# A change to a kernel

A Trainium2 kernel in raw Bass. Each change is traced through the code before it is run; then its result is given, and at the end why.

## The inputs

From the reference program:

~~~python
kernel_name = 'mk_gnn_preln_d4_gnn_r32_650ca6'
~~~

The reference program's inputs, by name, type and shape:

~~~text
x: float32 [3125, 128]
src: int32 [100000]
dst: int32 [100000]
L0_gnn_W1: float32 [128, 256]
L0_gnn_b1: float32 [256]
L0_gnn_W2: float32 [256, 128]
L0_gnn_b2: float32 [128]
L0_gnn_eps: float32 []
L1_gnn_W1: float32 [128, 128]
L1_gnn_b1: float32 [128]
L1_gnn_W2: float32 [128, 128]
L1_gnn_b2: float32 [128]
L2_gnn_W1: float32 [4, 128, 128]
L2_gnn_b1: float32 [4, 128]
L2_gnn_W2: float32 [4, 128, 128]
L2_gnn_b2: float32 [4, 128]
L2_gnn_gamma: float32 [4, 128]
L2_gnn_beta: float32 [4, 128]
L3_gnn_l1_w: float32 [3, 128, 128]
L3_gnn_l1_b: float32 [3, 128]
L3_gnn_bn_gamma: float32 [384]
L3_gnn_bn_beta: float32 [384]
L3_gnn_l2_w: float32 [3, 384, 128]
L3_gnn_l2_b: float32 [3, 128]
L3_gnn_fp_w: float32 [384, 128]
L3_gnn_fp_b: float32 [128]
~~~

## The kernel

This version passes the check below. Parts that the changes do not touch are left out, as marked.

~~~python
from contextlib import ExitStack
import concourse.bass as bass
from concourse import mybir
F32 = mybir.dt.float32
BF16 = mybir.dt.bfloat16
F16 = mybir.dt.float16
I32 = mybir.dt.int32
ALU = mybir.AluOpType
ACT = mybir.ActivationFunctionType
AX = mybir.AxisListType
P = 128
CH = 128
GC = 2
GE = GC * CH
WINS = (7, 11, 17, 21)
WIN = max(WINS)
HG = 7
RING = 7
GW = 20
# ... lines 20 to 23 left out
        self.eng, self.sem, self.n, self.off = eng, sem, 0, 0
# ... lines 25 to 27 left out
    def sync(self):
        self.eng.wait_ge(self.sem, self.off + self.n)
# ... lines 30 to 38 left out
def build(nc, a, out):
    N, D = a["x"].shape
    E = a["src"].shape[0]
    assert D == P
    PN = divisor(N, P)
    NT = N // PN
# ... lines 45 to 48 left out
    G = -(-E // GE)
    G = -(-G // (2 * HG)) * 2 * HG
    assert G > E // GE
    QG = divisor(G, P)
    KR = G // QG
    NCH = G * GC
    STEPS = G // (2 * HG)
    NTP = NT + NT % 2
    assert KR == len(WINS) and QG % (2 * HG) == 0
    RESTS = [w - 1 for w in WINS]
# ... lines 59 to 69 stand in the diff
    GWN = -(-N // GW)
    assert GWN * GW <= AW and NT * GW <= 512
    FULL = E // GE
    HC = HG * GC
    assert (2 * HC) % RING == 0 and HC >= RING + HG and HC % 2 == 0 and NCH % 2 == 0
    LAYERS = a["L2_gnn_W1"].shape[0]
    FW = P + 2
    X0 = P
    LOW = 2048.0
# ... lines 79 to 87 left out
    for _, n in reversed(SPANS):
# ... lines 89 to 91 left out
    TURN = ((0, 8, "act"), (8, 8, "dve"), (16, 8, "act"), (24, 1, "dve"))
    assert NT == 25
    ctx = ExitStack()
    with ctx:
        def sb(name, shape, dt):
            return ctx.enter_context(nc.sbuf_tensor(name, shape, dt))
        def sem(name):
            return ctx.enter_context(nc.semaphore(name))
        def dram(name, shape, dt):
            return nc.dram_tensor(name, shape, dt).ap()
        RW = KR * GE
        OHW = -(-KWP // 64) * 64
        IOW = sum(KWS[:3]) + P
        SRW = max(RW, HC * P // 2)
        FTW = (STEPS + 1) * 16
        ADJ = sb("ADJ", [P, NT, AW], BF16)
# ... lines 108 to 113 left out
        WB = sb("WB", [P, max(4 * P + 6 * NT, 3 * P + 18 * NT)], F32)
        EXPD = WB[:, 4 * P + 6 * NT + 2:5 * P + 6 * NT + 2]
        STATS = WB[:, 3 * P:3 * P + 18 * NT].rearrange("p (q t c) -> p q t c", q=3, c=6)
        LNS = WB[:, 4 * P:4 * P + 6 * NT].rearrange("p (t c) -> p t c", c=6)
        BB = sb("BB", [P, P], F32)
        IDF = sb("IDF", [P, P], F32)
        IDB = sb("IDB", [P, P], BF16)
        WL1 = sb("WL1", [P, 3, P], F32)
        INV = sb("INV", [P, P], F32)
        STW = sb("STW", [P, 4 * P], F32)
        ST = STW[:, 0:2 * FW].rearrange("p (k f) -> p k f", k=2)
        SFG = sb("SFG", [P, 4, P], F32)
        SF, SG = SFG[:, 0:2, :], SFG[:, 2:4, :]
        HID = SFG[:, :, :].rearrange("p q n -> p (q n)")
        SMW = 11 * NT + 27
        SM = sb("SM", [P, SMW], F32)
        FL = sb("FL", [P, 4], I32)
# ... lines 131 to 136 left out
        LOT = sb("LOT", [P, P], BF16)
        LOX = WL1[:, 1, :].bitcast(BF16)[:, 0:P]
        PS = ctx.enter_context(nc.psum_tensor("PS", [P, 8, 512], F32))
# ... lines 140 to 148 left out
        SDV = small(NT)
        RS = small(NT)
        NBI = small(NT)
        MX = small(NT)
        SE = small(NT)
        TMP = small(NT)
# ... lines 155 to 168 left out
        ONEB = small(1).bitcast(BF16)[:, 0:1]
# ... lines 170 to 175 left out
        IOK = [XRf[:, c0:c0 + KWS[0] // 2].bitcast(F16),
# ... lines 177 to 184 left out
        FT = XRf[:, c0:c0 + FTW].bitcast(I32)
        dst_f, src_f, til_f, key_f = (HPf[:, k * RW:(k + 1) * RW] for k in range(4))
        iota_i = HPf[:, 0:IOW].bitcast(I32)
        OHK = [HPb[:, k * OHW:k * OHW + OHW] for k in range(RING)]
        c0 = RING * OHW
        OHP = [HPb[:, c0 + k * HC * P:c0 + (k + 1) * HC * P].rearrange("p (n c) -> p n c", c=HC) for k in range(2)]
# ... lines 191 to 195 left out
        KT, PT, KGT = (Zf[:, k * NCH:(k + 1) * NCH] for k in range(3))
        PTH = Zf[:, 3 * NCH:3 * NCH + (NCH + HC) // 2].bitcast(F16)
        iota_z = Zf[:, 3 * NCH + (NCH + HC) // 2:NT * P].bitcast(I32)
        iota_g = KT[:, 0:GW * NT].bitcast(I32)
        XT0 = (N - 1) // 2 * 2 - 2 * P
        XS = ADJ[:, :, XT0:XT0 + 2 * P].bitcast(F32)
        z0 = -(-(3 * NCH + (NCH + HC) // 2) // 4) * 4
        PIECES = [Zf[:, NCH + t * P:NCH + (t + 1) * P] for t in range(12)] + \
            [Zf[:, z0 + t * P:z0 + (t + 1) * P] for t in range(3)] + \
            [XRf[:, t * P:(t + 1) * P] for t in range(8)] + [XRf[:, 15 * P:16 * P], HPf[:, NT * FW + 822:NT * FW + 822 + P]]
        assert NCH + 12 * P <= 3 * NCH and z0 + 3 * P <= NT * P and 8 * P <= RW and RW + HC * P // 2 <= 15 * P
        assert len(PIECES) == NT and 2 * (NT * FW + 822) >= c0 + KWS[3] and NT * FW + 822 + P <= HPf.shape[1]
        PIECES = [v.bitcast(F16).rearrange("p (q f) -> p q f", q=2) for v in PIECES]
        XRES = [XRf[:, j * P:(j + 1) * P] for j in range(NT)]
# ... lines 210 to 216 stand in the diff
        ROWP = HPf[:, NT * FW:NT * FW + PIECE]
        JUNK = HPb[:, 2 * (NT * FW + PIECE):2 * (NT * FW + PIECE) + PIECE]
        ABSW, HOPB = WL1[:, 0, :], WL1[:, 2, :]
        GAT, LOS = (HPf[:, NT * FW + k * 4 * P:NT * FW + (k + 1) * 4 * P] for k in range(2))
# ... lines 221 to 227 stand in the diff
        deg_d, flag_d = dram("deg_d", [NT, N], BF16), dram("flag_d", [NT], F32)
        di_d, s1_d = (dram(n, [N], F32) for n in ("di_d", "s1_d"))
# ... lines 230 to 236 stand in the diff
        s_dve0, s_dve1, s_act1, s_pool0 = (sem(n) for n in ("s_dve0", "s_dve1", "s_act1", "s_pool0"))
        s_rowt, s_rowc = sem("s_rowt"), sem("s_rowc")
        s_frow, s_fsum = (sem("s_f%d" % k) for k in range(2))
        s_flag, s_flag2 = sem("s_flag"), sem("s_flag2")
        s_oh = sem("s_oh")
        s_ohx = sem("s_ohx")
        s_mv = sem("s_mv")
        s_add = sem("s_add")
        s_bline = sem("s_bline")
        s_goh, s_gox, s_gline, s_glo, s_gpool = (sem("s_g" + n) for n in ("oh", "ox", "line", "lo", "pool"))
        s_lox, s_lom, s_lod, s_loc = (sem("s_lo" + n) for n in "xmdc")
        s_lol = [sem(f"s_lol{k}") for k in range(2)]
        s_adj = sem("s_adj")
        PHASES = {"L0": "zt ez d1 rg d2 z ex dg", "L1a": "d1 rg d2 z", "L1b": "lo tr x", "L2": "d1 rg d2 z",
                  "L3a": "d1 tr z y ht tt he d0 y0", "L3b": "lo y", "L3c": "lo tr x z", "L3d": ""}
        ev = {p: {n: sem(f"{p}_{n}") for n in ("agg red hi hp " + more).split()}
# ... lines 253 to 255 left out
        s_ln = [[sem(f"ln{k}_{m}") for m in range((3, 3, 5, 4)[k])] for k in range(4)]
        s_soft, s_sc = sem("s_soft"), [sem(f"s_sc{m}") for m in range(3)]
        s_bn = {n: sem("bn_" + n) for n in ("var", "sd", "ab", "rel", "tr", "w")}
        s_wt = sem("s_wt")
        s_at = {n: sem("at_" + n) for n in ("tr", "act", "dve")}
        s_y, s_yl0, s_vw, s_vt, s_vc, s_vm, s_vv, s_vr, s_vq, s_vd = (sem("s_v%d" % k) for k in range(10))
        s_yl = [s_yl0] + [sem(f"s_yl{k}") for k in range(1, 4)]
        s_null, s_xg = sem("s_null"), sem("s_xg")
        s_q1b, s_y0 = sem("s_q1b"), sem("s_y0")
# ... lines 265 to 270 stand in the diff
        def col(v):
            return v.rearrange("(p o) -> p o", o=1)
        def bcast(v, n=P):
            return v.rearrange("(o n) -> o n", o=1).broadcast_to([n, v.shape[0]])
# ... lines 275 to 281 left out
        def program(role, e):
            pe, act, dve, pool, sp = (role == r for r in ("pe", "act", "dve", "pool", "sp"))
            n_in = 2 * (sum(1 for k in range(KR) if FULL - k * QG > 0) + (1 if E % GE else 0))
            if sp:
                e.wait_ge(s_pad, 2)
# ... lines 287 to 298 left out
            if act:
# ... lines 300 to 309 left out
                e.dma_start(B_L0[:, :], a["L0_gnn_b1"].rearrange("(k p) -> p k", p=P),
                            allow_slow_non_contiguous=True).then_inc(s_w, 16)
                for q, n in enumerate(("b1", "b2", "gamma", "beta")):
                    e.dma_start(B_L2[:, q, :], a["L2_gnn_" + n].rearrange("l p -> p l"),
                                allow_slow_non_contiguous=True).then_inc(s_w, 16)
# ... lines 315 to 318 left out
            if pool:
# ... lines 320 to 340 left out
                e.sem_inc(s_const, 1)
                e.wait_ge(s_rowt, 6)
                half = NT // 2 + 1
# ... lines 344 to 352 left out
                line(e.tensor_copy(IOK[3][:, 0:NTP], iota_z[:, 0:NTP]))
                line.sync()
                e.sem_inc(s_const, 1)
            if dve:
                line = Line(e, s_dve0)
# ... lines 358 to 363 stand in the diff
                e.wait_ge(s_w1, 48)
                far = (E + 1.0) ** 0.5 * P ** 0.5
                absw = SG[:, 1, :]
                absolute(e, line, absw, WL1[:, 0])
# ... lines 368 to 422 left out
                line.sync()
                for k in range(KR):
                    line(e.tensor_scalar(t3[:, k, :], t3[:, k, :], ST[:, 0, k:k + 1], None, ALU.add))
                line.sync()
# ... lines 427 to 442 stand in the diff
                dense = float(DENSE)
# ... lines 444 to 450 stand in the diff
                line(e.memset(FT[0:1, 8 + 16 * STEPS:8 + 16 * STEPS + HG], 0))
                line(e.memset(SG[0:QG, 0, :], 0.0))
                line(e.memset(SG[0:QG, 1, :], 0.0))
                cmp3 = src_i[0:QG, :].bitcast(F32).rearrange("p (k e) -> p k e", k=KR)
                line(e.tensor_tensor(cmp3[:, :, 0:GE - 1], d[:, :, 0:GE - 1], d[:, :, 1:GE], ALU.is_gt))
                line.sync()
                first, mid = d[:, :, 0], d[:, :, CH]
# ... lines 458 to 465 left out
                for k in range(KR):
                    line(e.tensor_scalar(flags[:, k, 2:3], w[0][:, k:k + 1], float(RESTS[k]), None, ALU.is_gt))
                for c, v in ((1, first), (2, mid)):
                    line(e.scalar_tensor_tensor(out=w[c], in0=v, scalar=dense, in1=w[c],
                                                op0=ALU.is_ge, op1=ALU.mult))
                    line.sync()
# ... lines 472 to 478 stand in the diff
                line.sync()
                e.sem_inc(s_frow, 1)
                line(e.tensor_copy(IOC, IOP.rearrange("p (n o) -> p n o", o=1).broadcast_to([P, P, HC])))
                e.wait_ge(s_fsum, 1)
                line(e.tensor_scalar(FL[0:1, 0:1], P3[0:1, 0:1], 0.0, None, ALU.is_gt))
# ... lines 484 to 491 left out
            if pe:
                e.wait_ge(s_const, 2)
                e.wait_ge(s_rows, 1)
                for n, (_, src, bank) in enumerate(tables):
                    s3 = src.rearrange("p (k h e) -> p k h e", k=KR, h=GC)
                    for h in range(GC):
                        if h:
                            e.wait_ge(s_rowc, 2 * n + 1)
                        for k in range(KR):
                            mm = e.transpose(PS[:, bank, k * QG:(k + 1) * QG], s3[0:QG, k, h, :], IDF[0:QG, 0:QG])
# ... lines 502 to 517 left out
            with e.Else():
                if dve:
                    e.memset(FL[0:1, 1:2], 1).then_inc(s_flag2, 1)
            e.wait_ge(s_flag2, 1)
            bad2 = e.value_load(FL[0:1, 1:2], min_val=0, max_val=1)
            with e.If(bad2 == 0):
                part_b()
                layers(role, e, False, line)
            with e.Else():
# ... lines 527 to 640 stand in the diff
                    line.sync()
                    e.sem_inc(s_flag2, 1)
                def part_a():
                    e.wait_ge(s_rowc, 6)
                    line(e.tensor_copy(PTH[:, 0:NCH], PT))
                    line(e.memset(PTH[:, NCH:NCH + HC], 0.0))
                    for h in range(2):
                        line(e.memset(OHP[h][:, PN:PD, :], 1.0))
                        line(e.memset(OHP[h][:, PD:P, :], 0.0))
# ... lines 650 to 767 stand in the diff
            ACC = PS[:, 0, 0:KV]
            if role == "pool":
                e.wait_ge(s_rowc, 6)
                line = Line(e, s_gpool)
                line(e.iota(iota_g, [[1, KV]], base=0, channel_multiplier=0))
                line.sync()
                e.sem_inc(s_const, 1)
            if role == "dve":
                e.wait_ge(s_rowc, 6)
                line = Line(e, s_gline)
                e.wait_ge(s_const, 5)
                e.tensor_copy(IOL, iota_g)
                line(e.memset(WBASE, -float(KV)))
                e.wait_ge(s_x, 16)
# ... lines 782 to 794 left out
                for w in line.loop(GWN, 3):
# ... lines 796 to 806 left out
                    hi = ADJ[0:PD, :, bass.ds(w * GW, GW)]
# ... lines 808 to 811 left out
            if role == "pe":
                def product(w, c, k, first, last):
                    e.wait_ge(s_goh, (w * NCH + c + 1) * 2 + 2)
                    e.matmul(ACC, OHG[k], OHK[k][:, 0:KV], start=first, stop=last,
                             skip_group_check=True).then_inc(s_gox, 1)
# ... lines 817 to 857 left out
        def layers(role, e, general, line):
# ... lines 859 to 872 left out
            def remainder_landed(group, n):
                e.wait_ge(s_lol[group // GROUPS], ((group % GROUPS) * NT * NT + n) * 16)
            if dve:
                diag = ADJ[0:PN].rearrange("p t d -> p (t d)")[:, 0:(NT - 1) * (AW + PN)]\
# ... lines 877 to 883 stand in the diff
                e.tensor_tensor(diag[:, n:], diag[:, n:], ones[:, n:], ALU.add).then_inc(s_adj, 1)
                last = ADJ[0:PN, NT - 1, (NT - 1) * PN:NT * PN]
                e.tensor_tensor(last, last, IDB[0:PN, 0:PN], ALU.add).then_inc(s_adj, 1)
            def stats_of(j):
                return e.bn_stats(LNS[0:PN, bass.ds(j, 1), :].rearrange("p o c -> p (o c)"), tile_of(XR, j))
# ... lines 889 to 892 left out
            def high_part(ph, b, z=None):
                zb, hi, lo = block(b)
                e.activation(hi, zb if z is None else z, ACT.Copy, scale=1.0 if ph in ONE_SUM else 1 / LOW)\
                 .then_inc(ev[ph]["hi"], 1)
            def low_part(ph, b, n, z=None):
                done(ev[ph]["hi"], n)
                zb, hi, lo = block(b)
                e.scalar_tensor_tensor(out=lo, in0=hi, scalar=-1.0 if ph in ONE_SUM else -LOW,
                                       in1=zb if z is None else z, op0=ALU.mult, op1=ALU.add)\
                 .then_inc(ev[ph]["hp"], 1)
# ... lines 903 to 920 left out
            def sum_tiles(E_, H, c, accs, turned, group, before, spans=SPANS):
                j0, nt = spans[c]
                for t in range(NT):
# ... lines 924 to 928 left out
                    for q in range(2):
                        two = accs[0] is not accs[1]
                        to = accs[q].rearrange("p (j d) -> p j d", d=PN) if turned else accs[q]
                        mm = e.matmul(to, H[0:PN, t, q, 0:P], cols, start=(t == 0 and (two or q == 0)),
                                      stop=(t == NT - 1 and (two or q == 1)), skip_group_check=general)
                if general:
                    for j in range(j0, j0 + nt):
                        with e.Fori(0, NT) as t:
                            remainder_landed(group, j * NT + t + 1)
                            for q in range(2):
                                mm = e.matmul(accs[q][:, (j - j0) * PN:(j - j0 + 1) * PN],
                                              H[0:PN, bass.ds(t, 1), q, 0:P].rearrange("p o f -> p (o f)"),
                                              LOT[0:PN, 0:PN], start=False, stop=True, skip_group_check=True)
                            mm.then_inc(s_lom, 1)
                    e.wait_ge(s_lom, (group * NT + j0 + nt) * NT + 1)
                    e.sem_inc(E_["agg"], 1)
                else:
                    mm.then_inc(E_["agg"], 1)
            def turn_back(E_, c, off=0):
                done(E_["red"], c + 1)
                done(E_["x"], off + c)
                for m in range(SPANS[c][1]):
                    mm = e.transpose(PS[0:PN, 6, m * P:(m + 1) * P], GAT[:, m * PN:(m + 1) * PN], IDF[:, :])
                mm.then_inc(E_["tr"], 1)
# ... lines 953 to 959 left out
            s_stat1, s_sd1, s_rs1 = s_ln[1]
            ACC0 = [PS[:, 1, :], PS[:, 0, :]]
            ZT, HIDP, OUTP, DEGP = (PS[:, b, :] for b in (2, 3, 5, 6))
            DG = 2 if general else 1
# ... lines 964 to 983 stand in the diff
                    j0, nt = SPANS[c]
                    e.wait_ge(s_rs1, c + 1)
                    e.dma_start(di_d[j0 * PN:(j0 + nt) * PN].rearrange("(t p) -> p t", p=PN), DI[0:PN, j0:j0 + nt],
                                allow_slow_non_contiguous=True).then_inc(s, 16)
                for c, (j0, nt) in enumerate(SPANS):
                    cols = slice(j0 * PN, (j0 + nt) * PN)
                    k = degree_landed(c, 0) - 32
                    e.dma_start(deg_d[:, cols].rearrange("(o t) d -> o t d", o=1), ADJ[PN:PD, :, cols]).then_inc(s_dt, 16)
# ... lines 992 to 995 left out
                    if general:
                        done(E0["dg"], DG * c + 1)
                        e.dma_start(DT[0:NT, 0:nt * PN],
                                    lo_d[PN:PD, :, cols].rearrange("o t d -> (o t) d")).then_inc(s_dt, 16)
# ... lines 1000 to 1249 left out
                            done(E1["hp"], first_tile[t] + 1)
# ... lines 1251 to 1326 left out
                            done(E1b["hp"], first_tile[t] + 1)
# ... lines 1328 to 1379 left out
            SUMS = WB[:, 3 * P + 6 * NT:3 * P + 11 * NT].rearrange("p (t k) -> p t k", k=NB)
            SLOTS = (7, 6, 6, 6)
# ... lines 1382 to 1483 left out
                    e.sem_inc(s_bn["var"], 1)
# ... lines 1485 to 1595 left out
            RSU, NBU = MX, SE
# ... lines 1597 to 1599 left out
                def low(b):
                    zb = GZ[0:PN].rearrange("p (t f) -> p t f", f=P)
                    for m in range(MINE3, BT):
                        j = b * BT + m
                        line(e.tensor_scalar(zb[:, m, :], XR[0:PN, j, :], RS[0:PN, j:j + 1], NBI[0:PN, j:j + 1],
                                             ALU.mult, ALU.add))
                    line.sync()
                    done(E3["hi"], (b + 1) * BT)
                    e.wait_ge(s_z3, (b + 1) * MINE3)
                    ts = slice(b * BT, (b + 1) * BT)
                    e.scalar_tensor_tensor(out=HP[0:PN, ts, 1, 0:P], in0=zb, scalar=0.0, in1=HP[0:PN, ts, 0, 0:P],
                                           op0=ALU.max, op1=ALU.subtract).then_inc(E3["hp"], 1)
# ... lines 1612 to 1617 left out
                    e.sem_inc(E2["hp"], 1)
# ... lines 1619 to 1720 left out
            VW = HPf[:, 0:9 * P]
            CB = HPf[:, 18 * P:21 * P]
            YT = [HPf[:, 9 * P:12 * P], HPf[:, 12 * P:15 * P], HPf[:, 15 * P:18 * P], HID[:, 0:3 * P]]
# ... lines 1724 to 1948 left out
                                done(E3b["hp"], first_tile3[t] + 1)
# ... lines 1950 to 2036 left out
                e.sem_inc(s_bn["var"], 1)
# ... lines 2038 to 2079 left out
                def high(j, k, n):
                    e.wait_ge(s_vd, n + 2)
                    e.activation(HB[0:PN, bass.ds(j, 1), 0, :].rearrange("p o f -> p (o f)"),
                                 S3[k % 2][0:PN, 2 * P:3 * P], ACT.Copy, scale=di(j)).then_inc(Ec["hi"], 1)
# ... lines 2084 to 2209 left out
                            done(Ed["hp"], first_tile[t] + 1)
# ... lines 2211 to 2255 left out
~~~

## The check

Each version is built for the chip and then run in the instruction-level simulator with its race detector on. The run must end, and the outputs must be finite and agree with the reference within bounds. A version can fail by a data race, a semaphore race, a deadlock, NaN or inf, wrong values, a read of memory that it has not written, or a refusal by the build. The simulator fills memory that was never written with NaN and refuses most reads of bytes that still belong to an earlier tile.

## Change 1, to the kernel above

~~~diff
--- before.py
+++ after.py
@@ -59,11 +59,13 @@
     KWS = [NTP + r * NT for r in RESTS]
     KWP = max(KWS)
     QS = QG // (2 * HG)
-    DENSE = min(128, N // 2)
-    CHECKED, PART_B = QS, QS + 2
-    NORM_END = PART_B + 8
+    DENSE = min(80, N // 2)
+    CHECKED, PART_B = QS - 2, QS
+    JOIN = CHECKED * 2 * HG
+    ADDS = JOIN + 1
+    BANKS = 4
     PD = PN + 1
-    assert PD <= P and QS < PART_B < 2 * QS < NORM_END < 3 * QS
+    assert PD <= P and CHECKED > 0 and QS > 1 and NT // 2 + 6 < 4 * QS
     assert max(RESTS) * NT <= 512 and all(w % 2 == 0 for w in KWS) and NT * WIN < 2048
     AW = N + WIN
     AW += AW % 2
@@ -210,7 +212,12 @@
         XRES[0:6] = [Zf[:, j * P:(j + 1) * P] for j in range(6)]
         XRES[6], XRES[7], XRES[15] = (Zf[:, 3 * NCH + k * P:3 * NCH + (k + 1) * P] for k in range(3))
         MOVED = (0, 1, 2, 3, 4, 5, 6, 7, 15)
-        ZSLOT = [STW[:, k * P:(k + 1) * P] for k in range(4)] + [HID[:, k * P:(k + 1) * P] for k in range(2)]
+        ZSLOT = [HID[:, k * P:(k + 1) * P] for k in range(4)]
+        FD = STW[:, 0:FTW].bitcast(I32)
+        FPREV = ADJ[:, NT - 1, 1024:1024 + 2 * FTW].bitcast(I32)
+        FDIF = ADJ[:, NT - 2, 1024:1024 + 2 * FTW].bitcast(F32)
+        FCUR = ADJ[:, NT - 3, 1024:1024 + 2 * FTW].bitcast(F32)
+        assert FTW <= 4 * P and 1024 + 2 * FTW <= XT0
         DT = HPf[:, NT * FW + 4 * P:NT * FW + 6 * P].bitcast(BF16)
         GZ = HPf[:, NT * FW:NT * FW + 5 * P]
         PIECE = BT * PN
@@ -221,7 +228,7 @@
         HB = Zf[:, 0:NT * P].bitcast(F16).rearrange("p (t q f) -> p t q f", t=NT, q=2)
         XIN = HPf[:, 0:NT * P].rearrange("p (t f) -> p t f", t=NT)
         IOC = XRf[:, RW:RW + HC * P // 2].bitcast(F16).rearrange("p (n c) -> p n c", c=HC)
-        base_d = dram("base_d", [G + 1], I32)
+        base_d = dram("base_d", [G + 2], I32)
         lo_d = dram("lo_d", [P, NT, AW], BF16)
         y_d = dram("y_d", [3, P, N], F32)
         q1_d = dram("q1_d", [NT, PN, P], F32)
@@ -230,7 +237,7 @@
         AG = [PS[:, 0, :], PS[:, 1, :]]
         TP, P1, P2, P3 = (PS[:, b, :] for b in (2, 3, 4, 5))
         RB = [PS[:, 4:6, :].rearrange("p b c -> p (b c)"), PS[:, 6:8, :].rearrange("p b c -> p (b c)")]
-        WPS = [PS[:, 0, :], PS[:, 1, :]]
+        WPS = [PS[:, b, :] for b in range(BANKS)]
         CPS = [PS[:, 4, :], PS[:, 5, :]]
         s_in, s_w1, s_w, s_x, s_base, s_const, s_pad, s_rows = (sem("s_" + n) for n in
                                                           ("in", "w1", "w", "x", "base", "const", "pad", "rows"))
@@ -265,6 +272,7 @@
         s_q1, s_q1l = sem("s_q1"), sem("s_q1l")
         s_dout, s_dib, s_inv = sem("s_dout"), sem("s_dib"), sem("s_inv")
         s_dt, s_home = sem("s_dt"), sem("s_home")
+        s_first = sem("s_first")
         credited = [s for p in PHASES for n, s in ev[p].items() if not (p == "L3d" and n in ("lo", "tr", "x"))] + [s_y, s_y0, s_q1, s_q1l,
                                                                   s_vr, s_vq, s_vd, s_vd, s_lom,
                                                                   s_q1b, s_bn["w"]]
@@ -358,6 +366,7 @@
                 e.memset(dst_i, N).then_inc(s_pad, 1)
                 e.memset(src_i, PAD_SRC).then_inc(s_pad, 1)
                 e.memset(FL[:, 3:4], N).then_inc(s_pad, 1)
+                e.memset(FL[:, 2:3], 0).then_inc(s_pad, 1)
                 line(e.memset(ONEC, 1.0))
                 line(e.memset(ONEB, 1.0))
                 line(e.memset(EPSC, EPS))
@@ -427,16 +436,18 @@
                 e.sem_inc(s_rows, 1)
             if sp:
                 e.wait_ge(s_in, 16 * n_in)
-                e.wait_ge(s_pad, 3)
-                e.dma_start(base_d[0:G].rearrange("(k q) -> q k", k=KR),
+                e.wait_ge(s_pad, 4)
+                e.dma_start(base_d[1:G + 1].rearrange("(k q) -> q k", k=KR),
                             dst_i[0:QG, :].rearrange("p (k e) -> p k e", k=KR)[:, :, 0],
                             allow_slow_non_contiguous=True).then_inc(s_base, 16)
-                e.dma_start(base_d[G:G + 1].rearrange("(o n) -> o n", o=1), FL[0:1, 3:4]).then_inc(s_base, 16)
-                e.wait_ge(s_base, 32)
-                e.dma_start(ST[0:QG, 1, 0:KR].bitcast(I32), base_d[1:G + 1].rearrange("(k q) -> q k", k=KR),
+                e.dma_start(base_d[G + 1:G + 2].rearrange("(o n) -> o n", o=1), FL[0:1, 3:4]).then_inc(s_base, 16)
+                e.dma_start(base_d[0:1].rearrange("(o n) -> o n", o=1), FL[0:1, 2:3]).then_inc(s_base, 16)
+                e.wait_ge(s_base, 48)
+                e.dma_start(ST[0:QG, 1, 0:KR].bitcast(I32), base_d[2:G + 2].rearrange("(k q) -> q k", k=KR),
                             allow_slow_non_contiguous=True).then_inc(s_base, 16)
-                e.dma_start(FT[0:1, 8:8 + 16 * STEPS].rearrange("o (s g) -> o s g", g=8)[:, :, 0:HG],
-                            base_d[0:G].rearrange("(o s g) -> o s g", o=1, g=HG)).then_inc(s_base, 16)
+                for v, lo in ((FT, 1), (FPREV, 0)):
+                    e.dma_start(v[0:1, 8:8 + 16 * STEPS].rearrange("o (s g) -> o s g", g=8)[:, :, 0:HG],
+                                base_d[lo:lo + G].rearrange("(o s g) -> o s g", o=1, g=HG)).then_inc(s_base, 16)
                 e.wait_ge(s_const, 2)
                 e.dma_start(XS[0:PN], a["x"].rearrange("(t p) f -> p t f", p=PN)).then_inc(s_x, 16)
             if dve:
@@ -444,7 +455,7 @@
                 d = d3[0:QG]
                 flags = SG[0:QG, 0, 0:6 * KR].rearrange("p (k c) -> p k c", c=6)
                 nxt = SF[0:QG, 0, 0:KR]
-                e.wait_ge(s_base, 64)
+                e.wait_ge(s_base, 96)
                 line(e.tensor_copy(nxt, ST[0:QG, 1, 0:KR].bitcast(I32)))
                 line(e.memset(FT[0:1, :].rearrange("o (s g) -> o s g", g=8)[:, :, HG:8], 0))
                 line(e.memset(FT[0:1, 0:HG], 0))
@@ -472,7 +483,7 @@
                     line(e.scalar_tensor_tensor(out=flags[:, :, 2 + c], in0=v, scalar=float(N), in1=w[c],
                                                 op0=ALU.is_lt, op1=ALU.mult))
                 line(e.tensor_scalar(flags[0:1, 0, 5:6], first[0:1, 0:1], 0.0, None, ALU.is_gt))
-                line(e.tensor_scalar(flags[0:1, 1, 5:6], first[0:1, CHECKED // QS:CHECKED // QS + 1], dense, None,
+                line(e.tensor_scalar(flags[0:1, 1, 5:6], FT[0:1, 8 + 16 * CHECKED:9 + 16 * CHECKED], dense, None,
                                      ALU.is_lt))
                 line.sync()
                 line(e.tensor_reduce(SF[0:QG, 1, 0:1], SG[0:QG, 0, 0:6 * KR], AX.X, ALU.add))
@@ -527,114 +538,141 @@
                 general_build(role, e)
                 line.n = 0
                 layers(role, e, True, line)
-        def first_norm(role, e, line, xs):
+        def first_norm(e, xs):
             E0 = ev["L0"]
             stats, sd, rs = s_ln[0]
             mean, var = MV[0:PN, :, 0], MV[0:PN, :, 1]
-            def statistics(tiles):
-                for j in tiles:
-                    line(e.bn_stats(LNS[0:PN, j, :], xs[0:PN, j, :]))
-            def moments():
+            def statistics(line, j):
+                line(e.bn_stats(LNS[0:PN, j, :], xs[0:PN, j, :]))
+            def moment(line, k):
                 me, ve, mo, vo = (LNS[0:PN, :, c] for c in (1, 2, 4, 5))
                 line.sync()
-                line(e.tensor_tensor(mean, me, mo, ALU.add))
-                line(e.tensor_tensor(TMP[0:PN], me, mo, ALU.subtract))
-                line(e.tensor_tensor(var, ve, vo, ALU.add))
-                line.sync()
-                line(e.tensor_tensor(TMP[0:PN], TMP[0:PN], TMP[0:PN], ALU.mult))
-                line(e.tensor_scalar(var, var, 1.0 / P, None, ALU.mult))
-                line.sync()
-                line(e.scalar_tensor_tensor(out=var, in0=TMP[0:PN], scalar=0.25, in1=var, op0=ALU.mult, op1=ALU.add))
-                line.sync()
+                if k == 0:
+                    line(e.tensor_tensor(mean, me, mo, ALU.add))
+                    line(e.tensor_tensor(TMP[0:PN], me, mo, ALU.subtract))
+                    line(e.tensor_tensor(var, ve, vo, ALU.add))
+                if k == 1:
+                    line(e.tensor_tensor(TMP[0:PN], TMP[0:PN], TMP[0:PN], ALU.mult))
+                    line(e.tensor_scalar(var, var, 1.0 / P, None, ALU.mult))
+                if k == 2:
+                    line(e.scalar_tensor_tensor(out=var, in0=TMP[0:PN], scalar=0.25, in1=var, op0=ALU.mult,
+                                                op1=ALU.add))
+            def moments_told():
                 e.sem_inc(stats, 1)
-            def scales():
-                e.wait_ge(sd, 1)
-                line(e.reciprocal(RS[0:PN], SDV[0:PN]))
-                line.sync()
-                line(e.tensor_scalar(RS[0:PN], RS[0:PN], LOW, None, ALU.mult))
-                line.sync()
-                line(e.scalar_tensor_tensor(out=NBI[0:PN], in0=mean, scalar=-0.5, in1=RS[0:PN], op0=ALU.mult,
-                                            op1=ALU.mult))
-                line.sync()
-                e.sem_inc(rs, 1)
-            def low(tiles):
-                for j in tiles:
-                    e.wait_ge(E0["hi"], 2 * j + 3)
-                    e.tensor_tensor(PIECES[j][0:PN, 1, :], ZSLOT[j % 6][0:PN], PIECES[j][0:PN, 0, :], ALU.subtract)\
-                     .then_inc(E0["hp"], 1)
+            def scale(line, k):
+                if k == 0:
+                    e.wait_ge(sd, 1)
+                    line(e.reciprocal(RS[0:PN], SDV[0:PN]))
+                if k == 1:
+                    line.sync()
+                    line(e.tensor_scalar(RS[0:PN], RS[0:PN], LOW, None, ALU.mult))
+                if k == 2:
+                    line.sync()
+                    line(e.scalar_tensor_tensor(out=NBI[0:PN], in0=mean, scalar=-0.5, in1=RS[0:PN], op0=ALU.mult,
+                                                op1=ALU.mult))
+                if k == 3:
+                    line.sync()
+                    e.sem_inc(rs, 1)
+            def low(j):
+                e.wait_ge(E0["hi"], 2 * j + 3)
+                e.tensor_tensor(PIECES[j][0:PN, 1, :], ZSLOT[j % 4][0:PN], PIECES[j][0:PN, 0, :], ALU.subtract)\
+                 .then_inc(E0["hp"], 1)
             def root():
                 e.wait_ge(stats, 1)
                 e.activation(SDV[0:PN], var, ACT.Sqrt, bias=EPSC[0:PN]).then_inc(sd, 1)
-            def high(tiles):
-                for j in tiles:
-                    if j == 0:
-                        e.wait_ge(rs, 1)
-                        e.wait_ge(s_const, 3)
-                    if j >= 6:
-                        e.wait_ge(E0["hp"], j - 4)
-                    e.activation(PIECES[j][0:PN, 0, :], xs[0:PN, j, :], ACT.Relu, bias=NBI[0:PN, j:j + 1],
-                                 scale=RS[0:PN, j:j + 1]).then_inc(E0["hi"], 1)
-                    e.activation(ZSLOT[j % 6][0:PN], xs[0:PN, j, :], ACT.Relu, bias=NBI[0:PN, j:j + 1],
-                                 scale=RS[0:PN, j:j + 1]).then_inc(E0["hi"], 1)
-            return statistics, moments, scales, low, root, high
+            def high(j, k):
+                if j == 0 and k == 0:
+                    e.wait_ge(rs, 1)
+                    e.wait_ge(s_const, 3)
+                if j >= 4 and k == 0:
+                    e.wait_ge(E0["hp"], j - 2)
+                to = ZSLOT[j % 4][0:PN] if k else PIECES[j][0:PN, 0, :]
+                e.activation(to, xs[0:PN, j, :], ACT.Relu, bias=NBI[0:PN, j:j + 1], scale=RS[0:PN, j:j + 1])\
+                 .then_inc(E0["hi"], 1)
+            return statistics, moment, moments_told, scale, low, root, high
         def quick_build(role, e, after):
-            statistics, moments, scales, low, root, high = first_norm(role, e, after, XS)
-            NORM0 = 2 * PART_B
-            def thirds(h):
-                return range(max(0, 3 * h), min(NT, 3 * h + 3))
+            statistics, moment, moments_told, scale, low, root, high = first_norm(e, XS)
+            STATS0, HIGH0 = 8, 16
+            HALVES = 2 * STEPS
             def nothing():
                 pass
-            PER = 2 * HC
             if role == "dve":
                 line = Line(e, s_bline)
                 regs = [e.alloc_register(f"vb{k}") for k in range(8)]
                 HALF = HG // 2
                 def source_one_hots(n0, h):
                     e.tensor_tensor(OHP[h][:, 0:PN, :], IOC[:, 0:PN, :],
-                                    PTH[:, bass.ds(n0, HC)].rearrange("p (o c) -> p o c", o=1)
+                                    PTH[:, n0:n0 + HC].rearrange("p (o c) -> p o c", o=1)
                                     .broadcast_to([P, PN, HC]), ALU.is_equal).then_inc(s_oh, 1)
                 def add_first_column(vals, n0, h, g):
                     n = n0 + g
                     if g == 0:
-                        e.wait_ge(s_ohx, (n0 + HG) * GC + RING)
-                        e.wait_ge(s_mv, n0 + HALF + 2)
+                        e.wait_ge(s_ohx, (min(n0 + HG, ADDS)) * GC + RING)
+                        e.wait_ge(s_mv, n0 + (HALF if n0 < JOIN else 0) + 2)
                     if g == HALF + 1:
                         e.wait_ge(s_mv, n0 + HG - 1 + 2)
                     e.wait_ge(s_add, n + 2 * HG)
                     to = ADJ[0:PD, :, bass.ds(vals[g], 1)].rearrange("p t o -> p (t o)")
                     e.tensor_tensor(to, to, CPS[h][0:PD, g * NT:(g + 1) * NT], ALU.add).then_inc(s_add, 1)
-                def load_bases(i, h):
-                    e.load(regs, FT[0:1, bass.ds((i * 2 + h) * 8, 8)])
+                def load_bases(n):
+                    e.load(regs, FT[0:1, n * 8:n * 8 + 8])
                     return [e.snap(r, min_val=0, max_val=N) for r in regs]
-                def half(i, h, q, first=False):
-                    n0 = i * PER + h * HC
+                def differences(k):
+                    if k == 0:
+                        line(e.memset(FPREV[0:1, 8:8 + 8 * HALVES].rearrange("o (s g) -> o s g", g=8)[:, :, HG:8], 0))
+                        line.sync()
+                        line(e.tensor_copy(FDIF[0:1, 8:8 + 8 * HALVES], FPREV[0:1, 8:8 + 8 * HALVES]))
+                        line(e.tensor_copy(FCUR[0:1, 8:8 + 8 * HALVES], FT[0:1, 8:8 + 8 * HALVES]))
+                        line.sync()
+                    if k == 1:
+                        line.sync()
+                        line(e.tensor_tensor(FDIF[0:1, 8:8 + 8 * HALVES], FCUR[0:1, 8:8 + 8 * HALVES],
+                                             FDIF[0:1, 8:8 + 8 * HALVES], ALU.subtract))
+                    if k == 2:
+                        line.sync()
+                        line(e.tensor_scalar(FD[0:1, 8:8 + 8 * HALVES], FDIF[0:1, 8:8 + 8 * HALVES], -1.0, 0.0, ALU.add,
+                                             ALU.max))
+                    if k == 3:
+                        line.sync()
+                        e.sem_inc(s_first, 1)
+                def half(n, between):
+                    q, h, n0 = n // (2 * QS), n % 2, n * HC
                     for m in range(HC):
                         k = (h * HC + m) % RING
                         if m % 2 == 0:
                             e.wait_ge(s_ohx, n0 + m + 2)
                         if m == 0:
                             source_one_hots(n0, h)
-                        e.tensor_scalar(OHK[k][:, 0:KWS[q]], IOK[q], KT[:, bass.ds(n0 + m, 1)], None, ALU.is_equal)\
+                        e.tensor_scalar(OHK[k][:, 0:KWS[q]], IOK[q], KT[:, n0 + m:n0 + m + 1], None, ALU.is_equal)\
                          .then_inc(s_oh, 1)
-                        if m == 0 and not first:
-                            before = load_bases(i, h)
-                        if m % 2 and not first:
-                            add_first_column(before, i * 2 * HG + (h - 1) * HG, 1 - h, m // 2)
-                def after_half(n):
-                    if 0 <= n - NORM0 < 5:
-                        statistics(range(5 * (n - NORM0), 5 * (n - NORM0) + 5))
-                    if n == NORM0 + 4:
-                        moments()
-                    if n == NORM0 + 6:
-                        scales()
-                    low(thirds(n - NORM0 - 7))
+                        if m == 0 and 0 < n <= 2 * CHECKED + 1:
+                            before = load_bases(n)
+                        if m % 2 and 0 < n and (n - 1) * HG + m // 2 < ADDS:
+                            add_first_column(before, (n - 1) * HG, 1 - h, m // 2)
+                        between(n, m)
+                def between_a(n, m):
+                    if n == 2 and m in (4, 7, 10, 13):
+                        differences((m - 4) // 3)
+                    if STATS0 <= n < STATS0 + 5 and m % 2 == 0 and m < 10:
+                        if n == STATS0 and m == 0:
+                            e.wait_ge(s_x, 16)
+                        statistics(line, (n - STATS0) * 5 + m // 2)
+                    if n == STATS0 + 5 and m in (2, 5, 8, 11):
+                        moment(line, (m - 2) // 3)
+                def between_b(n, m):
+                    if n == HIGH0 - 1 and m in (2, 6, 10, 13):
+                        scale(after, (m - 1) // 4)
+                    if n > HIGH0 and m in (5, 11):
+                        j = (n - HIGH0 - 1) * 2 + m // 6
+                        if j < NT:
+                            low(j)
                 def largest_counts():
-                    e.wait_ge(s_base, 96)
+                    e.wait_ge(s_base, 128)
                     line(e.tensor_reduce(TMP[0:NT, 0:1], LOT[0:NT, 0:DENSE], AX.X, ALU.max))
                     line.sync()
                     e.sem_inc(s_frow, 1)
                 def decide():
-                    e.wait_ge(s_base, 128)
+                    e.wait_ge(s_base, 160)
                     line(e.tensor_reduce(TMP[0:1, 1:2], SDV[0:1, 0:NT], AX.X, ALU.max))
                     line.sync()
                     line(e.tensor_scalar(FL[0:1, 1:2], TMP[0:1, 1:2], 256.0, None, ALU.is_ge))
@@ -650,118 +688,119 @@
                     line.sync()
                     e.sem_inc(s_ohx, RING)
                     e.sem_inc(s_add, 2 * HG)
-                    half(0, 0, 0, True)
-                    half(0, 1, 0)
-                    with e.Fori(1, QS) as i:
-                        for h in range(2):
-                            half(i, h, 0)
-                    for i in range(QS, PART_B):
-                        for h in range(2):
-                            half(i, h, 1)
-                        if i == CHECKED:
+                    for n in range(2 * PART_B):
+                        half(n, between_a)
+                        if n == 2 * CHECKED + 1:
                             largest_counts()
-                        if i == PART_B - 1:
-                            decide()
+                    decide()
                 def part_b():
-                    for i in range(PART_B, NORM_END):
-                        for h in range(2):
-                            half(i, h, i // QS)
-                            after_half(2 * i + h)
-                    for q in range(2, KR):
-                        if q == KR - 1:
+                    moments_told()
+                    for n in range(2 * PART_B, HALVES):
+                        if n == 2 * QS * (KR - 1):
                             e.wait_ge(s_const, 3)
-                        with e.Fori(max(q * QS, NORM_END), (q + 1) * QS) as i:
-                            for h in range(2):
-                                half(i, h, q)
-                    last = load_bases(STEPS, 0)
-                    for g in range(HG):
-                        add_first_column(last, G - HG, 1, g)
+                        half(n, between_b)
             if role == "sp":
                 def part_a():
-                    n = CHECKED * 2 * HG
-                    e.wait_ge(s_add, n + 2 * HG)
-                    e.wait_ge(s_mv, n + 2)
+                    e.wait_ge(s_add, JOIN + 2 * HG)
+                    e.wait_ge(s_mv, JOIN + 2)
                     e.dma_start(deg_d[:, 0:DENSE].rearrange("(o t) d -> o t d", o=1), ADJ[PN:PD, :, 0:DENSE])\
                      .then_inc(s_base, 16)
-                    e.wait_ge(s_base, 80)
+                    e.wait_ge(s_base, 112)
                     e.dma_start(LOT[0:NT, 0:DENSE], deg_d[:, 0:DENSE]).then_inc(s_base, 16)
                     e.wait_ge(s_frow, 2)
                     e.dma_start(col(flag_d), TMP[0:NT, 0:1], allow_slow_non_contiguous=True).then_inc(s_base, 16)
-                    e.wait_ge(s_base, 112)
+                    e.wait_ge(s_base, 144)
                     e.dma_start(SDV[0:1, 0:NT], flag_d.rearrange("(o t) -> o t", o=1)).then_inc(s_base, 16)
                 part_b = nothing
             if role == "pool":
                 part_a = part_b = nothing
             if role == "pe":
-                def step(i, q):
-                    for h in range(2):
-                        e.wait_ge(s_add, (i * 2 + h + 1) * HG)
-                        for m in range(h * HG, (h + 1) * HG):
-                            e.wait_ge(s_mv, i * 2 * HG + m + 1)
-                            g = m - h * HG
-                            for c in range(GC):
-                                k = (m * GC + c) % RING
-                                e.wait_ge(s_oh, i * (PER + 2) + h + 1 + m * GC + c + 1)
-                                first, last = c == 0, c == GC - 1
-                                lhs = OHP[h][:, :, g * GC + c]
-                                e.matmul(CPS[h][:, g * NT:(g + 1) * NT], lhs, OHK[k][:, 0:NT],
-                                         start=first, stop=last)
-                                e.matmul(WPS[m % 2][:, 0:RESTS[q] * NT], lhs, OHK[k][:, NTP:KWS[q]], start=first, stop=last)\
-                                 .then_inc(s_ohx, 1)
+                regs = [[e.alloc_register(f"pb{h}_{k}") for k in range(8)] for h in range(2)]
+                def load_places(n):
+                    e.load(regs[n % 2], FD[0:1, (n + 1) * 8:(n + 2) * 8])
+                def half(n):
+                    q, h = n // (2 * QS), n % 2
+                    if n * HG <= JOIN:
+                        e.wait_ge(s_add, (n + 1) * HG)
+                    if n * HG + HG > ADDS:
+                        places = [e.snap(r, min_val=0, max_val=RESTS[(n * HG + g - 1) // QG] - 1)
+                                  for g, r in enumerate(regs[h][0:HG])]
+                    for g in range(HG):
+                        group = n * HG + g
+                        joined = group >= ADDS
+                        rests = RESTS[q]
+                        before = RESTS[(group - 1) // QG]
+                        for c in range(GC):
+                            m = group * GC + c
+                            lhs = OHP[h][:, :, g * GC + c]
+                            e.wait_ge(s_oh, n + 1 + m + 1)
+                            if joined:
+                                to = WPS[(group - 1) % BANKS][:, 0:before * NT].rearrange("p (t d) -> p t d", t=NT)
+                                mm = e.matmul(to[:, :, bass.ds(places[g], 1)].rearrange("p t o -> p (t o)"), lhs,
+                                              OHK[m % RING][:, 0:NT], start=False, stop=True, skip_group_check=True)
+                                if c == GC - 1:
+                                    mm.then_inc(s_first, 1)
+                            else:
+                                e.matmul(CPS[h][:, g * NT:(g + 1) * NT], lhs, OHK[m % RING][:, 0:NT], start=(c == 0),
+                                         stop=(c == GC - 1), skip_group_check=True)
+                        if group >= 2:
+                            e.wait_ge(s_mv, group - 1)
+                        for c in range(GC):
+                            m = group * GC + c
+                            e.matmul(WPS[group % BANKS][:, 0:rests * NT], OHP[h][:, :, g * GC + c],
+                                     OHK[m % RING][:, NTP:KWS[q]], start=(c == 0), stop=(c == GC - 1),
+                                     skip_group_check=True).then_inc(s_ohx, 1)
+                        if g == 2 and (n + 2) * HG > ADDS and n + 1 < HALVES:
+                            if n * HG <= ADDS:
+                                e.wait_ge(s_first, 1)
+                            load_places(n + 1)
                 def part_a():
-                    with e.Fori(0, QS) as i:
-                        step(i, 0)
-                    with e.Fori(QS, PART_B) as i:
-                        step(i, 1)
+                    for n in range(2 * PART_B):
+                        half(n)
                 def part_b():
-                    with e.Fori(PART_B, 2 * QS) as i:
-                        step(i, 1)
-                    for q in range(2, KR):
-                        with e.Fori(q * QS, (q + 1) * QS) as i:
-                            step(i, q)
+                    load_places(2 * PART_B)
+                    for n in range(2 * PART_B, HALVES):
+                        half(n)
             if role == "act":
                 regs = [[e.alloc_register(f"ab{h}_{k}") for k in range(8)] for h in range(2)]
-                def load_bases(i, h):
-                    e.load(regs[h % 2], FT[0:1, bass.ds((i * 2 + h + 1) * 8, 8)])
-                def half(i, h, q):
-                    for m in range(h * HG, (h + 1) * HG):
-                        g = m - h * HG
-                        n = i * 2 * HG + m
-                        if g == 0:
-                            vals = [e.snap(r, min_val=0, max_val=N) for r in regs[h]]
-                        e.wait_ge(s_ohx, (n + 1) * GC + RING)
-                        e.wait_ge(s_mv, n + 2)
+                def load_bases(n):
+                    e.load(regs[n % 2], FT[0:1, (n + 1) * 8:(n + 2) * 8])
+                def half(n, between):
+                    q, h = n // (2 * QS), n % 2
+                    vals = [e.snap(r, min_val=0, max_val=N) for r in regs[h]]
+                    for g in range(HG):
+                        group = n * HG + g
+                        if JOIN <= group < G - 1:
+                            e.wait_ge(s_first, group - JOIN + 2)
+                        else:
+                            e.wait_ge(s_ohx, (group + 1) * GC + RING)
+                        e.wait_ge(s_mv, group + 2)
                         to = ADJ[0:PD, :, bass.ds(vals[g] + 1, RESTS[q])]
-                        e.copy(to, WPS[m % 2][0:PD, 0:RESTS[q] * NT].rearrange("p (t d) -> p t d", t=NT))\
+                        e.copy(to, WPS[group % BANKS][0:PD, 0:RESTS[q] * NT].rearrange("p (t d) -> p t d", t=NT))\
                          .then_inc(s_mv, 1)
                         if g == 2:
-                            load_bases(i, h + 1)
-                def after_half(n):
-                    if n == NORM0 + 4:
+                            load_bases(n + 1)
+                        between(n, g)
+                def between_a(n, g):
+                    pass
+                def between_b(n, g):
+                    if n == HIGH0 - 2 and g == 1:
                         root()
-                    high(thirds(n - NORM0 - 6))
+                    j = (n - HIGH0) * 2 + g // 3
+                    if n >= HIGH0 and g in (0, 1, 3, 4) and j < NT:
+                        high(j, g % 3)
                 def part_a():
-                    e.wait_ge(s_base, 64)
+                    e.wait_ge(s_base, 96)
                     e.wait_ge(s_const, 2)
                     e.sem_inc(s_mv, 2)
-                    load_bases(0, 0)
-                    with e.Fori(0, QS) as i:
-                        for h in range(2):
-                            half(i, h, 0)
-                    with e.Fori(QS, PART_B) as i:
-                        for h in range(2):
-                            half(i, h, 1)
+                    load_bases(0)
+                    for n in range(2 * PART_B):
+                        half(n, between_a)
                 def part_b():
-                    load_bases(PART_B - 1, 2)
+                    load_bases(2 * PART_B)
                     e.wait_ge(s_x, 16)
-                    for i in range(PART_B, NORM_END):
-                        for h in range(2):
-                            half(i, h, i // QS)
-                            after_half(2 * i + h)
-                    for q in range(2, KR):
-                        with e.Fori(max(q * QS, NORM_END), (q + 1) * QS) as i:
-                            for h in range(2):
-                                half(i, h, q)
+                    for n in range(2 * PART_B, HALVES):
+                        half(n, between_b)
             return part_a, part_b
         def general_build(role, e):
             KV = GW * NT
@@ -877,7 +916,7 @@
                     .rearrange("p (t d) -> p t d", t=NT - 1)[:, :, 0:PN]
                 ones = IDB[0:PN, 0:PN].rearrange("p (o d) -> p o d", o=1).broadcast_to([PN, NT - 1, PN])
                 if not general:
-                    e.wait_ge(s_add, G + 2 * HG)
+                    e.wait_ge(s_add, ADDS + 2 * HG)
                     e.wait_ge(s_mv, G + 2)
                 n = SPANS[0][1]
                 e.tensor_tensor(diag[:, 0:n], diag[:, 0:n], ones[:, 0:n], ALU.add).then_inc(s_adj, 1)
@@ -964,20 +1003,27 @@
             def degree_landed(c, p):
                 return 16 * ((1 + DG) * c + max(0, c - 1) + 2 + p)
             if general:
-                statistics, moments, scales, low, root, high = first_norm(role, e, line, XIN)
+                statistics, moment, moments_told, scale, low, root, high = first_norm(e, XIN)
                 if dve:
                     e.wait_ge(s_xg, 16)
-                    statistics(range(NT))
-                    moments()
-                    scales()
-                    low(range(NT))
+                    for j in range(NT):
+                        statistics(line, j)
+                    for k in range(4):
+                        moment(line, k)
+                    moments_told()
+                    for k in range(4):
+                        scale(line, k)
+                    for j in range(NT):
+                        low(j)
                 if act:
                     e.wait_ge(s_xg, 16)
                     root()
-                    high(range(NT))
+                    for j in range(NT):
+                        for k in range(2):
+                            high(j, k)
             if sp:
                 if not general:
-                    e.wait_ge(s_add, G + 2 * HG)
+                    e.wait_ge(s_add, ADDS + 2 * HG)
                     e.wait_ge(s_mv, G + 2)
                 xt = a["x"].rearrange("(t p) f -> p t f", p=PN)
                 def di_out(c, s):
~~~

### Trace

1. The diff, in order.
- Constants: DENSE 128→80, CHECKED = QS-2, PART_B = QS, JOIN, ADDS, BANKS = 4.
- ZSLOT becomes four slots in HID. FD lies in STW; FPREV, FDIF and FCUR lie in ADJ rows NT-1 to NT-3 from column 1024.
- `base_d` gets G+2 words, shifted by one. WPS takes banks 0-3. Semaphore `s_first` is new.
- `s_pad` gets a fourth step. `s_base` thresholds move: 48, 96, 112, 128, 144, 160.
- `first_norm` is split into pieces; statistics and moments move into part a, scales and high/low stay in part b.
- `quick_build` is unrolled over 4*QS*2 halves. Groups from ADDS on put their first column into the previous group's window in PSUM.
- `layers` waits `s_add` at ADDS + 2*HG; the general path calls the pieces in sequence.

2. Sizes. `NCH + 12 * P <= 3 * NCH` needs G >= 384, and `z0 + 3 * P <= NT * P` with NT = 25 rules out G = 448. With G a multiple of 14 and KR = 4, G = 392, QG = 98, QS = 7, STEPS = 28, HALVES = 56. FTW = 29*16 = 464 <= 512, so the new assert holds. NT//2+6 = 18 < 28. CHECKED = 5, JOIN = 70, ADDS = 71, part a is halves 0-13. N is not a constant in the kernel's lines; the inputs' list gives x as [3125, 128], so N is 3125. FD, FPREV and FT data occupy slots 1-56, words 8-455. ACT's last `load_bases(56)` reads FT 456:464, inside 464 and cleared by memset.

3. `s_base`: three writes give 48; ST, FT and FPREV loads give 96; DVE and ACT wait for 96. Part a's DMAs reach 112, 128, 144, 160, matching the waits. `s_pad` is waited at 4 before FL[0:1,2:3] is read. These counts agree.

4. Does the place arithmetic hold? FPREV slot g is base[g-1], with 0 for group 0. FD = max(base[g]-base[g-1]-1, 0). A window holds columns base+1 onward, so a difference of 3 gives place 2, correct. A difference of 0 would be clamped wrongly; whether such groups are all flagged depends on lines 458 to 465, left out. Differences above RESTS appear to be the `w[0]` flag, whose formation is left out too. Integer-to-fp32 copies and an int32 output are legal for VectorE.

5. `s_first`: DVE adds 1 at half 2 after `line.sync()`. PE waits for 1 in half 9, g = 2, before `load_places(10)`; its first own increment is group 71 in half 10. ACT at group 70 waits for 2, at group 390 for 322 = 1 + 321 joined groups. Group 391 waits on `s_ohx` 791. Can PE's increments meet its own first wait? They follow it in program order, so they cannot.

6. PSUM. Before writing WPS[g%4], PE waits `s_mv >= g-1`; ACT starts at 2, so group g-4 has been copied. The joined product writes bank (g-1)%4 with `start=False`; no `start=True` comes between that bank's window product and it, so its bits remain set. The Trainium skill's PSUM page says a matmul without `first_mm` adds where the bit is set, so the sum is right. ACT cannot read that bank before `s_first` shows the joined product. CPS[0] in half 10 holds only group 70 and has no later writer in the build, and half 11 reads it after `s_ohx >= 149`.

7. Ring progress. In half n at even m DVE waits `s_ohx >= n0+m+2`; with the credit of 7, chunk m-6 of this half has been consumed, which frees the slots for m and m+1. PE needs chunks of one group, two at a time, and does not need DVE's later adds from half 11 on. In half 15 DVE waits for `sd`, which ACT issues in half 14, g = 1; ACT waits for `rs` at half 16, given in half 15, m = 13. No cycle is visible.

8. Scratch in ADJ. FPREV's DMA is covered by `s_base` 96 for DVE. ACT windows from group 70 follow `s_first >= 2`, which follows DVE's last read. Groups below 70 start at columns well under 1024, at most 6 per group by the window flag. Whether Pool also clears these bytes is in lines 320 to 340, left out.

9. Now the moved `moment`. Which buffers does it write in part a? `if n == STATS0 + 5 and m in (2, 5, 8, 11)` is half 13. At m = 2, k = 0: `line(e.tensor_tensor(TMP[0:PN], me, mo, ALU.subtract))`. TMP is `small(NT)`, so all 25 columns on PN partitions are written, column 0 included.

10. Who else uses TMP then? After half 11 (`2 * CHECKED + 1`), `largest_counts` writes `TMP[0:NT, 0:1]`, syncs and increments `s_frow`. SP then does `e.wait_ge(s_frow, 2)` and issues `e.dma_start(col(flag_d), TMP[0:NT, 0:1], ...)`, completing as `s_base` 144. So a DMA reads TMP[0:25, 0] from about half 12 on.

11. Does DVE wait for that DMA before half 13, m = 2? Its waits in halves 12 and 13: `s_ohx` (from PE). Column adds stop: half 12 has (12-1)*7 = 77 >= 71, so no `s_mv` or `s_add` waits. `between_a` adds `line.sync()` on its own semaphore; `s_x` was waited in half 8. PE's waits in those halves are `s_oh` and `s_mv`; ACT's are `s_first` and `s_mv`. None carries SP's `s_base` 144. The first DVE wait that would is `e.wait_ge(s_base, 160)` in `decide()`, after half 13.

12. Could this have been ordered before? Earlier, `moments()` ran only from `after_half` in part b, behind `decide()` and its `s_base` 128 wait, after the flag DMAs. The move took the TMP write in front of that wait. The Trainium skill's DMA page says only the full completion count shows that a DMA has finished; nothing here waits for it. The DMA read and the VectorE write of TMP[0:25,0] are therefore unordered.

13. Is it harmless in time? A half of one-hots probably outlasts a small DMA, so values may well be right, but a detector that goes by ordering sees a write against a pending read on every quick run.

14. Remaining places. `decide` writes TMP[0:1,1:2] after the moments have synced. SDV is rewritten by `root` only in part b, after `decide`. HID slots follow the setup use of SFG. The deg DMA reads columns below 80 while later groups write at base70 >= 80, else the flag sends the kernel to the general path.

15. Weighing: the TMP write-after-read is certain by order on the quick path and is met before part b. The unseen equal-base flag and Pool's use of ADJ are possible only. The forecast is a data race on TMP between SP's flag DMA and DVE's moved moments.

Verdict before the run: it fails with a data race (chance of passing: 22 in 100).

### Result

The version failed with a data race.

~~~text
RaceCondition: Single-core race (core 0)
WRITE(SM) without proper synchronization with prior op READ(SM) that updates s_base to 144, but this WRITE only waited on s_base >= 128. The prior op is SDMA packets on HWDGE queue of SP (qSPDynamicHW) engines 0,1,2,3,4 (#19 on engine 0).
Prior Instruction I-92 :  SP DMACopy wait:S[s_f0]>=2 out=[dt.float32@flag_d_set:[[1, 25], [1, 1]]] in=[dt.float32@SM_set+250:[[302, 25], [1, 1]]] queue=qSPDynamicHW mode=Copy oob_is_err=True cce_op=AluOpType.bypass single_packet=False ant_dge_precooked=True  update:S[s_base]+=16
Current Instruction I-34186 : DVE TensorTensor out=[dt.float32@SM_set+250:[[302, 125], [1, 25]]] in=[dt.float32@WB_set+513:[[834, 125], [6, 25]], dt.float32@WB_set+516:[[834, 125], [6, 25]]] op=AluOpType.subtract  update:S[s_bline]++1
~~~

## Trying a fix

Steps 9 to 11 found this: `SM_set+250` is `TMP`, I-92 is SP's flag copy that brings `s_base` to 144, and I-34186 is the moved subtract, covered only to 128. The repair waits for 144 in `between_a`, because the general path also calls `moment`.

~~~diff
--- before.py
+++ after.py
@@ -658,4 +658,6 @@
                             e.wait_ge(s_x, 16)
                         statistics(line, (n - STATS0) * 5 + m // 2)
+                    if n == STATS0 + 5 and m == 2:
+                        e.wait_ge(s_base, 144)
                     if n == STATS0 + 5 and m in (2, 5, 8, 11):
                         moment(line, (m - 2) // 3)
~~~

The flag copy then completes before any of `TMP` is rewritten. SP needs only `s_frow` from half 11 and 70 earlier groups, so no cycle forms; its next copy, to 160, is issued after its own wait for 144, so the count is safe. Part b has not run under this schedule: `ZSLOT` with four slots, the late `PIECES` writes and left-out users of `MV` or `STW` remain the risk. A pass is likelier than not. Chance of passing: 73 in 100.

The patched version passed the check.

The pass confirms that one wait orders the pair. It shows no fault on the path that the check's inputs take; the printed lines do not show that this path includes part b, which the forecast doubted. The patched version was not run on a chip. The patch cures the fault. It gives up the overlap of the flag copy with DVE from half 13 at m = 2, also for the `mean` write, which does not touch `TMP`. A separate scratch for the moments would avoid that.

## Why change 1 failed

A compute engine may rewrite a DMA's source only where the write is ordered after the DMA's completion, in this kernel by a wait for its full completion count. The message reports that this order was missing, and the Trainium skill's DMA page says that only the full count shows that a DMA has finished. Before the change, `moments()` stood in part b, behind `decide()` and its wait for the final count, then 128. A chip lacks the order too; whether the copy would end before half 13, m = 2, there was not measured.

The trace in hindsight. The forecast was right. Steps 9 to 12 decided it: the message confirms their two instructions and the value 144; the half and the wait for 160 come from the code. Step 12's "only" leaves out the general path, where `layers` called `moments()` as well. Step 14's "only in part b" leaves out `root()` on that path in the same way.

Step 2's "so the new assert holds" tests only 464 <= 512. The other half, 1024 + 928 = 1952 <= XT0, needs N. The message's 125 partitions with NT = 25 give N = 3125 and XT0 = 2868, so it holds.

Steps 4, 8 and 14 rest partly on left-out lines. The patched version's pass raises no objection there for this check's inputs, and proves nothing for others.

To carry over. When a change moves work that writes a shared scratch buffer in front of a wait, list every DMA and every engine's instruction, the writing engine's own included, that may still use that buffer, and find what orders each before the new write. For a DMA that reads the buffer, before a compute engine's write, a wait for its full completion count does that, on the writing engine or on one that is ordered before the write. A wait on an earlier count of the same semaphore does not cover it.
